# A change to a kernel

A Trainium2 kernel in raw Bass. Each change is traced through the code before it is run; then its result is given, and at the end why.

## The inputs

From the reference program:

~~~python
kernel_name = 'mk_decoder_preln_d1_seqx_r2_9cd521'
~~~

The reference program's inputs, by name, type and shape:

~~~text
x: float32 [2, 2048, 512]
ctx_1024: float32 [2, 77, 512]
mask_BxS2_ik0: int32 [2, 77]
L0_attn_Wq: float32 [1024, 512]
L0_attn_Wk: float32 [1024, 512]
L0_attn_Wv: float32 [1024, 512]
L0_attn_Wo: float32 [512, 1024]
L0_attn_rel_bias: float32 [32, 16]
L0_xattn_Wq: float32 [512, 512]
L0_xattn_bq: float32 [512]
L0_xattn_Wk: float32 [512, 512]
L0_xattn_bk: float32 [512]
L0_xattn_Wv: float32 [512, 512]
L0_xattn_bv: float32 [512]
L0_xattn_Wo: float32 [512, 512]
L0_xattn_bo: float32 [512]
L0_ffn_routing_token: float32 [512]
L0_ffn_gamma_light: float32 [512]
L0_ffn_w1_light: float32 [512, 256]
L0_ffn_b1_light: float32 [256]
L0_ffn_w2_light: float32 [256, 512]
L0_ffn_b2_light: float32 [512]
L0_ffn_gamma_heavy: float32 [512]
L0_ffn_w1_heavy: float32 [512, 2048]
L0_ffn_b1_heavy: float32 [2048]
L0_ffn_w2_heavy: float32 [2048, 512]
L0_ffn_b2_heavy: float32 [512]
~~~

## The kernel

This version passes the check below. Parts that the changes do not touch are left out, as marked.

~~~python
from contextlib import ExitStack
import concourse.bass as bass
from concourse import mybir
F32 = mybir.dt.float32
F32R = mybir.dt.float32r
I32 = mybir.dt.int32
U32 = mybir.dt.uint32
ALU = mybir.AluOpType
ACT = mybir.ActivationFunctionType
AX = mybir.AxisListType
P = 128
NB, S, D = 2, 2048, 512
H, DK = 16, 64
INNER = H * DK
KT = D // P
NT = S // P
# ... lines 17 to 19 left out
QW = 1024
QBLK = S // QW
STEPS = QBLK * NT
NEAR = 3 * P
# ... lines 24 to 27 left out
QUARTER = 128
def near_columns(step):
    qb, kt = divmod(step, NT)
    first = (kt - 1) * P
    a = max(first, qb * QW, 0)
    b = min(first + NEAR, (qb + 1) * QW)
    return (a - qb * QW, b - qb * QW, a - first) if a < b else None
def segments(step):
    qb, kt = divmod(step, NT)
    near = near_columns(step)
    if near is None:
        return [(0, QW, "after" if kt * P < qb * QW else "before")]
# ... lines 40 to 72 left out
def attention(nc, io, scr):
    with ExitStack() as c:
        def sb(name, shape, dt=F32):
            return c.enter_context(nc.sbuf_tensor(name, shape, dt))
        def sem(name):
            return nc.alloc_semaphore(name)
        xn_hi = sb("xn_hi", [P, KT, S], F32R)
        xn_lo = sb("xn_lo", [P, KT, S], F32R)
        stacks = sb("stacks", [P, 2, 4, S], F32R)
        QA, KA, QB, KB = range(4)
        v_head = sb("v_head", [P, 2, NT, DK])
        probs = sb("probs", [P, PT_RING, QW])
        acc = sb("acc", [P, QBLK, QW])
# ... lines 86 to 90 left out
        ctx_out = sb("ctx_out", [P, QBLK, 512])
        sums = sb("sums", [P, QBLK, 512])
        x_in = sb("x_in", [P, 2, D])
        xn = sb("xn", [P, 2, D])
        v_out = sb("v_out", [P, 2, INNER])
        stats = sb("stats", [P, 2, 6])
        moments = sb("moments", [P, 2, 2])
        rstd = sb("rstd", [P, 2, 2])
        expo = sb("expo", [P, 1])
        ident = sb("ident", [P, P])
        ones = sb("ones", [P, DK])
        maxes = sb("maxes", [P, NT, 4])
        max_q = sb("max_q", [P, NT])
        neg_max = sb("neg_max", [P, NT])
        neg_row = sb("neg_row", [NT // 2, 2, P], F32R)
        rb_in = sb("rb_in", [BUCKETS, H])
        bucket = sb("bucket", [BUCKETS, RT])
        rb_t = sb("rb_t", [H, BUCKETS])
        rtab = sb("rtab", [H, RT])
        rconst = sb("rconst", [H, 4])
        wv_in = probs[:, :, :].rearrange("p a (b n) -> p (a b) n", n=1024)
        wv_hi = stacks[:, 1, 0:2, :].rearrange("p a (b n) -> p (a b) n", n=1024)
        wv_lo = stacks[:, 0, 0:2, :].rearrange("p a (b n) -> p (a b) n", n=1024)
        ps = c.enter_context(nc.psum_tensor("ps", [P, 8, 512], F32))
        SC, PV, AUX = 0, 4, 6
# ... lines 116 to 125 stand in the diff
        scr_ctx = scr["ctx"].rearrange("b h e s -> (b h) e s")
        def heads(engine, head):
            head(0, 0, 0, USES_FIRST, N_BEFORE, False)
            with engine.Fori(0, NH // 2 - 1) as j:
                n = j * 2 + 1
                head(n, j, 1, USES_MID, uses_before(n), True)
                head(n + 1, j + 1, 0, USES_MID, uses_before(n + 1), True)
            head(NH - 1, NH // 2 - 1, 1, USES_LAST, uses_before(NH - 1), True)
        @block.gpsimd
        def _(pool):
            pool.memset(ones[:], 1.0)
            pool.memset(expo[:], -0.5)
            pool.memset(ident[:], 0.0).then_inc(s["zeros"], 1)
            for side in range(2):
                pool.memset(stacks[0:64, side, QB, :].bitcast(F32), 0.0)
                pool.memset(stacks[0:64, side, KB, :].bitcast(F32), 0.0).then_inc(s["zeros"], 1)
            pool.wait_ge(s["zeros"], 3)
            for side in range(2):
                pool.memset(stacks[0:1, side, KB, :].bitcast(F32), 1.0)
            pool.affine_select(out=ident[:], in_=ident[:], compare_op=ALU.not_equal, fill=1.0, base=0,
                               pattern=[[-1, P]], channel_multiplier=1).then_inc(s["const_ready"], 1)
            def split_w(m):
                pool.wait_ge(s["w_hi"], m + 1)
                pool.tensor_tensor(w_lo[:], w_in[:], w_hi[:].bitcast(F32), ALU.subtract).then_inc(s["w_split"], 1)
            split_w(0)
            with pool.Fori(0, NB) as b:
# ... lines 152 to 156 left out
            def head(n, k, side, uses, base, carry):
                for st in range(STEPS):
                    qb, kt = divmod(st, NT)
                    if st == FIRST_MAX and uses is not USES_LAST:
                        split_w(n + 2)
                    if kt == 0:
                        continue
                    pool.wait_ge(s["exped"], n * STEPS + st + 1)
                    pr = probs[:, st % PT_RING, :]
                    if kt == 1:
                        if carry:
                            pool.wait_ge(s["sum_out"], 2 * n + qb - 1)
                        pool.tensor_tensor(acc[:, qb, :], probs[:, (st - 1) % PT_RING, :], pr, ALU.add).then_inc(s["summed"], 2)
                    else:
                        pool.wait_ge(s["summed"], n * STEPS + st)
                        pool.tensor_tensor(acc[:, qb, :], acc[:, qb, :], pr, ALU.add).then_inc(s["summed"], 1)
            heads(pool, head)
        @block.sync
        def _(sp):
            sp.dma_start(rb_in[:], io["rel_bias"]).then_inc(s["consts_in"], 16)
            sp.dma_start(bucket[:], io["bucket"]).then_inc(s["consts_in"], 16)
# ... lines 178 to 213 stand in the diff
                sp.dma_start(near_bias[:, side, :], scr["near"][h]).then_inc(s["near_in"][side], 16)
                sp.dma_start(far_bias[:, side, :], scr["rconst"][h].partition_broadcast(P)).then_inc(s["far_in"][side], 16)
                sp.wait_ge(s["w_split"], m + 1)
                sp.dma_start(w_in[:], io["wqk"][h_next]).then_inc(s["w_in"], 16)
            def dup(m, side, tb):
                cols = slice(tb * 512, (tb + 1) * 512)
                sp.wait_ge(s["evac_q"], 4 * m + tb + 1)
                sp.dma_start(stacks[64:128, side, QB, cols].bitcast(F32), stacks[0:64, side, QA, cols].bitcast(F32)).then_inc(s["dup"], 16)
                sp.wait_ge(s["evac_k"], 4 * m + tb + 1)
                sp.dma_start(stacks[0:64, side, KA, cols].bitcast(F32), stacks[64:128, side, KA, cols].bitcast(F32)).then_inc(s["dup"], 16)
            def guard(m, side, half):
                sp.wait_ge(s["neg_ready"], 2 * m + half + 1)
                sp.dma_start(stacks[0:1, side, QB, half * QW:(half + 1) * QW].bitcast(F32).rearrange("o (t p) -> o t p", p=P),
                             neg_row[:, half, :].bitcast(F32)).then_inc(s["neg_in"], 16)
            def store_ctx(n, qb):
                sp.wait_ge(s["ctx"], 2 * n + qb + 1)
                for half in range(2):
                    q0 = qb * QW + half * 512
                    sp.dma_start(scr_ctx[n, :, q0:q0 + 512], ctx_out[64 * half:64 * half + 64, qb, :]).then_inc(s["ctx_stored"][qb], 16)
            def head(n, h, h_next, side, prep=True, carry=True, reload=False):
# ... lines 234 to 241 left out
                if reload:
                    sp.wait_ge(s["evac_lo"], 4 * (n + 2))
                    sp.dma_start(xn_hi[:].bitcast(F32), scr["xn"][0]).then_inc(s["xn_loaded"], 16)
                    sp.dma_start(xn_lo[:].bitcast(F32), scr["xn"][1]).then_inc(s["xn_loaded"], 16)
# ... lines 246 to 250 left out
                if reload:
                    sp.wait_ge(s["xn_loaded"], 32)
                sp.sem_inc(s["xn_ready"], 1)
# ... lines 254 to 258 left out
            with sp.Fori(0, H // 2 - 2) as j:
# ... lines 260 to 265 left out
            with sp.Fori(0, H // 2 - 1) as j:
# ... lines 267 to 272 left out
            for qb in range(QBLK):
                sp.wait_ge(s["ctx_stored"][qb], NH * 32 + 1)
            sp.wait_ge(s["w_in"], 16 * (NH + 1))
        @block.tensor
        def _(pe):
# ... lines 278 to 280 left out
            w, xs = (w_hi, w_lo), (xn_hi, xn_lo)
            TERMS = [(k, i, j) for k in range(KT) for i, j in ((0, 0), (0, 1), (1, 0))]
            PIECE = len(TERMS) // (2 * SPOTS)
            with pe.Fori(0, NB) as b:
                def turn(t):
                    g = b * NT + t
                    pe.wait_ge(s["xn"], g + 1)
                    if t >= 2:
                        pe.wait_ge(s["xlo"], g - 1)
                    for k in range(KT):
                        mm = pe.transpose(ps[:, t % 2, k * P:(k + 1) * P], xn[:, t % 2, k * P:(k + 1) * P], ident[:])
                    mm.then_inc(s["turned"], 1)
                def values(t):
                    g = b * NT + t
                    pe.wait_ge(s["xlo"], g + 1)
                    if t == 0:
                        pe.wait_ge(s["wv_lo"], 1)
                    for half in range(2):
                        v = 2 * t + half
                        if v >= 4:
                            pe.wait_ge(s["vout"], b * (2 * NT) + v - 3)
# ... lines 302 to 311 left out
            def use(u, base, n, m, side, piece=None):
# ... lines 313 to 316 left out
                if kind == "proj":
                    if arg == 0 and piece in (None, 0):
                        pe.wait_ge(s["xn_ready"], m + 1)
# ... lines 320 to 337 left out
                else:
                    of = n - arg
                    pe.wait_ge(s["summed"], of * STEPS + NT * (arg + 1))
                    pe.matmul(out[0:64, :], ones[:], acc[:, arg, 0:512], start=True, stop=True)
                    pe.matmul(out[64:128, :], ones[:], acc[:, arg, 512:1024], start=True, stop=True).then_inc(s["aux"], 1)
            def scores(n, side, st, half, carry):
                qb, kt = divmod(st, NT)
                if half == 0:
                    if kt == 0:
                        pe.wait_ge(s["neg_in"], 16 * (2 * n + qb + 1))
                    if st >= 2 or carry:
                        pe.wait_ge(s["exped"], n * STEPS + st - 1)
                keys = slice(kt * P, (kt + 1) * P)
                q = slice(qb * QW + half * 512, qb * QW + half * 512 + 512)
# ... lines 352 to 356 left out
            def value(n, k, side, st, carry):
                qb, kt = divmod(st, NT)
# ... lines 359 to 361 left out
                if kt == 0 and carry:
                    pe.wait_ge(s["ctx"], 2 * n + qb - 1)
                for half in range(2):
                    mm = pe.matmul(ps[64 * half:64 * half + 64, PV + qb, :], v_head[:, side, kt, :],
# ... lines 366 to 386 left out
                    spare(st, 2)
            pe.wait_ge(s["vout"], NB * 2 * NT)
            for u in USES_BEFORE:
                use(u, 0, 0, 0, 0)
            heads(pe, head)
            for st in range(STEPS - LAG, STEPS):
                value(NH - 1, None, 1, st, True)
            use(("sum", 1, 0, 0, 0, 1, 0), uses_before(NH - 1) + len(USES_LAST), NH, None, None)
        @block.scalar
        def _(act):
            act.wait_ge(s["bias_mm"], 1)
            act.copy(rtab[:], ps[0:H, AUX, :]).then_inc(s["bias_table"], 1)
            def split_w(m):
                act.wait_ge(s["w_in"], 16 * (m + 1))
                act.copy(w_hi[:], w_in[:]).then_inc(s["w_hi"], 1)
            split_w(0)
            act.wait_ge(s["wv_in"], 16)
            act.copy(wv_hi, wv_in).then_inc(s["wv_hi"], 1)
            with act.Fori(0, NB) as b:
# ... lines 406 to 426 stand in the diff
                cols = slice(tb * 512, (tb + 1) * 512)
                act.wait_ge(s["aux"], base + i + 1)
                act.copy(stacks[0:64, side, QA, cols], out[0:64, :]).then_inc(s["evac_q"], 1)
                act.copy(stacks[64:128, side, KA, cols], out[64:128, :]).then_inc(s["evac_k"], 1)
            def sums_out(i, bank, base, arg):
                act.wait_ge(s["aux"], base + i + 1)
                act.copy(sums[:, arg, :], ps[:, AUX + bank, :]).then_inc(s["sum_out"], 1)
            for u in USES_BEFORE:
                if u[0] == "proj":
                    proj_hi(u, 0, 0, 0)
            split_w(1)
            def head(n, k, side, uses, base, carry):
                for st in range(STEPS):
                    act.wait_ge(s["scored"], n * STEPS + st + 1)
                    if st == 0:
                        act.wait_ge(s["far_in"][side], k * 16 + 16)
                    if st in NEAR_STEPS:
                        act.wait_ge(s["biased"], n * len(NEAR_STEPS) + NEAR_STEPS.index(st) + 1)
                    if st >= PT_RING or carry:
# ... lines 446 to 448 left out
                    for a, z, which in segments(st):
                        bias = {"before": far_bias[:, side, 1:2], "after": far_bias[:, side, 0:1], "near": 0.0}[which]
                        ins = act.activation(probs[:, st % PT_RING, a:z], sc[:, a:z], ACT.Exp, bias=bias)
# ... lines 452 to 462 left out
        def _(dve):
# ... lines 464 to 466 left out
            dve.tensor_reduce(rconst[:, 2:3], rb_t[:], AX.X, ALU.max).then_inc(s["bias_table"], 1)
            dve.wait_ge(s["wv_hi"], 1)
            dve.tensor_tensor(wv_lo, wv_in, wv_hi.bitcast(F32), ALU.subtract).then_inc(s["wv_lo"], 1)
            with dve.Fori(0, NB) as b:
                def stat(t):
                    g = b * NT + t
                    dve.wait_ge(s["x_in"][t % 2], b * (8 * NT) + 16 * (t // 2 + 1))
                    dve.bn_stats(stats[:, t % 2, :], x_in[:, t % 2, :]).then_inc(s["stat"], 1)
                    dve.wait_ge(s["stat"], g + 1)
                    dve.sem_inc(s["held"], 1)
                    dve.bn_aggr(moments[:, t % 2, :], stats[:, t % 2, :]).then_inc(s["moment"], 1)
                    dve.wait_ge(s["moment"], g + 1)
                    dve.tensor_scalar(rstd[:, t % 2, 0:1], moments[:, t % 2, 1:2], EPS, None, ALU.add).then_inc(s["rstd1"], 1)
                def norm(t):
# ... lines 481 to 484 left out
                    dve.tensor_scalar(xn[:, t % 2, :], x_in[:, t % 2, :], moments[:, t % 2, 0:1], rstd[:, t % 2, 1:2],
                                      ALU.subtract, ALU.mult).then_inc(s["xn"], 1)
                def lo(t):
                    g = b * NT + t
                    dve.wait_ge(s["xhi"], g + 1)
                    dve.tensor_tensor(xn_lo[:, :, t * P:(t + 1) * P], ps[:, t % 2, :].rearrange("p (k n) -> p k n", k=KT),
                                      xn_hi[:, :, t * P:(t + 1) * P].bitcast(F32), ALU.subtract).then_inc(s["xlo"], 1)
# ... lines 492 to 500 left out
            def use(u, base, n, m, side, k):
                kind, arg, step, spot, i, bank, prior = u
                out = ps[:, AUX + bank, :]
                if kind == "sum":
                    dve.wait_ge(s["sum_out"], 2 * (n - arg) + arg + 1)
                    dve.sem_inc(s["aux_free"], 1)
                    return
                dve.wait_ge(s["aux"], base + i + 1)
                if kind == "proj":
                    cols = slice(arg * 512, (arg + 1) * 512)
                    dve.wait_ge(s["evac_k"], 4 * m + arg + 1)
                    dve.tensor_tensor(stacks[64:128, side, QA, cols], out[0:64, :], stacks[0:64, side, QA, cols].bitcast(F32), ALU.subtract)
                    dve.tensor_tensor(stacks[64:128, side, KB, cols], out[64:128, :], stacks[64:128, side, KA, cols].bitcast(F32),
                                      ALU.subtract).then_inc(s["evac_lo"], 1)
                    dve.wait_ge(s["evac_lo"], 4 * m + arg + 1)
                    dve.sem_inc(s["aux_free"], 1)
                elif kind == "max":
                    qt, kc = divmod(arg, 4)
                    dve.tensor_reduce(maxes[:, qt, kc:kc + 1], out, AX.X, ALU.max).then_inc(s["aux_free"], 1)
                    if arg % (MAX_CHUNKS // 2) == MAX_CHUNKS // 2 - 1:
                        half = arg // (MAX_CHUNKS // 2)
                        q = slice(half * 8, half * 8 + 8)
                        dve.wait_ge(s["aux_free"], base + i + 1)
                        dve.tensor_reduce(max_q[:, q], maxes[:, q, :], AX.X, ALU.max).then_inc(s["neg1"], 1)
# ... lines 525 to 527 left out
                        dve.tensor_scalar(neg_max[:, q], max_q[:, q], -1.0, far_bias[:, side, 2:3], ALU.mult, ALU.subtract).then_inc(s["turn_in"], 1)
                else:
                    dve.tensor_copy(neg_row[:, arg, :], out[0:NT // 2, 0:P]).then_inc(s["neg_ready"], 1)
                    dve.wait_ge(s["neg_ready"], 2 * (m if arg == 0 else n) + arg + 1)
                    dve.sem_inc(s["aux_free"], 1)
            def reciprocals(n, qb, piece):
                cols = slice(piece * QUARTER, (piece + 1) * QUARTER)
                dve.reciprocal(sums[:, qb, cols], sums[:, qb, cols]).then_inc(s["recip"], 1)
            def context(n, qb, carry):
                dve.wait_ge(s["recip"], 8 * n + 4 * qb + 4)
                dve.wait_ge(s["pved"], n * STEPS + NT * (qb + 1))
                if carry:
                    dve.wait_ge(s["ctx_stored"][qb], n * 32 + 1)
                dve.tensor_tensor(ctx_out[:, qb, :], ps[:, PV + qb, :], sums[:, qb, :], ALU.mult).then_inc(s["ctx"], 1)
            for u in USES_BEFORE:
                use(u, 0, 0, 0, 0, 0)
            def head(n, k, side, uses, base, carry):
                for st in range(STEPS):
                    near = near_columns(st)
                    if near:
# ... lines 548 to 552 left out
                        dve.tensor_tensor(sc, sc, near_bias[:, side, j0:j0 + z - a], ALU.add).then_inc(s["biased"], 1)
# ... lines 554 to 556 left out
                    for qb in range(QBLK):
                        if qb == 1 and not carry:
                            continue
                        piece = st - SUM_OF[qb] - 1
                        if 0 <= piece < 4:
                            reciprocals(n - qb, qb, piece)
                        if piece == 4:
                            context(n - qb, qb, carry)
# ... lines 565 to 571 left out
def all_of(s):
    return [x for v in s.values() for x in (v if isinstance(v, tuple) else (v,))]
TB = 4
NTILES = NB * NT
NBLK = NTILES // TB
# ... lines 577 to 583 left out
def middle(nc, io, scr, out):
    with ExitStack() as c:
        def sb(name, shape, dt=F32):
            return c.enter_context(nc.sbuf_tensor("m_" + name, shape, dt))
        def sem(name):
            return nc.alloc_semaphore("m_" + name)
# ... lines 590 to 604 left out
        ctx = sb("ctx", [P, 2, INNER // P, P])
# ... lines 606 to 625 left out
        ps = c.enter_context(nc.psum_tensor("m_ps", [P, 8, 512], F32))
        scores_ps = ps[:, 0:3, :].rearrange("p a n -> p (a n)")[:, 0:CH * CL]
        TP, WO, PV, W1, TURN, WO2, Q2, W2, ROWS = 3, 5, 6, 7, 6, 5, 7, 6, 5
        s = {n: sem(n) for n in """const weights_kv weights_1 weights_2 k2mm k2 k2_kept v2mm v2 v2_now wo x1 xb1 st1 mo1 ep1 pw1 xn1 tr1
            turned1 q2mm q2 emm e1 mx e2 ex sm rc p tp pt o2mm o2 w2mm x2 xb2 st2 mo2 ep2 pw2 xn3 ss sq1 sq2 dot r3 rt turned3
            gmm gelu ymm y w1 mask1 zero held held_pe held_pool s_stored""".split()}
        for n in ("ctx_in", "x_in", "y_stored", "r3_stored"):
            s[n] = (sem(n + "0"), sem(n + "1"))
# ... lines 634 to 636 left out
        scr_ctx = scr["ctx"].rearrange("b h e s -> b (h e) s").rearrange("b (k p) (t s) -> b t p k s", p=P, s=P)
        scr_r3 = scr["r3"].rearrange("(j p) d -> j p d", p=P)
# ... lines 639 to 648 left out
        def iterations(engine, iteration):
            for j in range(AGES):
                iteration(j, j, lambda age, j=j: age <= j)
            with engine.Fori(1, NBLK) as i:
# ... lines 653 to 657 left out
        def _(sp):
# ... lines 659 to 663 left out
            for t in range(2):
                sp.dma_start(ctx[:, t, :, :], scr_ctx[0, t]).then_inc(s["ctx_in"][t], 16)
                sp.dma_start(x[:, t, :], rows_in[t]).then_inc(s["x_in"][t], 16)
# ... lines 667 to 674 left out
            def iteration(j, a, here, last=False):
                side = a % 2
                if here(0) and not last:
                    sp.wait_ge(s["wo"], j + 1)
                    sp.dma_start(ctx[:, side, :, :], scr_ctx[(j + 2) // NT, (j + 2) % NT]).then_inc(s["ctx_in"][side], 16)
                if here(2):
                    sp.wait_ge(s["r3"], j - 1)
                    sp.dma_start(scr_r3[j - 2], r3[:, side, :]).then_inc(s["r3_stored"][side], 16)
                    if a == 1:
                        sp.dma_start(scr["s"][(j - 5) // TB], sdot[:]).then_inc(s["s_stored"], 16)
                    sp.wait_ge(s["xb2"], j - 1)
                if here(0) and not last:
                    sp.dma_start(x[:, (a + 2) % 4, :], rows_in[j + 2]).then_inc(s["x_in"][side], 16)
# ... lines 688 to 692 left out
            with sp.Fori(1, NBLK - 1) as i:
# ... lines 694 to 702 left out
        def _(pool):
# ... lines 704 to 710 left out
            for b in range(NB):
                pool.wait_ge(s["k2"], b + 1)
                for m in range(CM):
                    keys = k2[:, b, m, :].rearrange("p (h c) -> p h c", c=CL)
                    ins = pool.tensor_tensor(keys, keys, keep[:, b, :].unsqueeze(1).to_broadcast([P, HPT, CL]), ALU.mult)
# ... lines 716 to 718 left out
            def iteration(j, a, here):
                if a == 2 and here(2):
                    pool.wait_ge(s["v2"], NB)
                    if known(j - 2):
                        pool.wait_ge(s["o2mm"], j - 2)
                        pool.sem_inc(s["held_pool"], 1)
                    pool.tensor_copy(v2_now[:], v2[:, (j - 2) // NT, :]).then_inc(s["v2_now"], 1)
                if here(0):
# ... lines 727 to 730 left out
                    pool.tensor_tensor(xb[:, a, :], x[:, a, :], bo[:], ALU.add).then_inc(s["xb1"], 1)
                if here(2):
# ... lines 733 to 736 left out
                    pool.tensor_tensor(xb[:, (a + 2) % 4, :], x[:, (a + 2) % 4, :], b2[:], ALU.add).then_inc(s["xb2"], 1)
            iterations(pool, iteration)
        @block.tensor
        def _(pe):
# ... lines 741 to 757 left out
            def iteration(j, a, here):
                if here(1):
# ... lines 760 to 762 left out
                    batch = (j - 1) // NT
                    for m in range(CM):
                        at, end = m * HPT * CL, (m + 1) * HPT * CL
                        cuts = [at] + [n for n in (512, 1024) if at < n < end] + [end]
                        for lo, hi in zip(cuts, cuts[1:]):
                            mm = pe.matmul(scores_ps[:, lo:hi], q2[:, m, :], k2[:, batch, m, lo - at:hi - at], start=True, stop=True)
# ... lines 769 to 777 left out
                if here(0):
# ... lines 779 to 781 left out
                    for k in range(INNER // P):
                        mm = pe.matmul(ps[:, WO, :], ctx[:, a % 2, k, :], wo[:, k, :], start=k == 0, stop=k == INNER // P - 1)
# ... lines 784 to 852 left out
        def _(act):
            act.wait_ge(s["weights_kv"], N_KV)
            act.wait_ge(s["zero"], 1)
            for b in range(NB):
                act.wait_ge(s["k2mm"], b + 1)
                for m in range(CM):
                    for hh in range(HPT):
                        r = slice(CK * hh, CK * hh + CK)
# ... lines 861 to 863 left out
            def iteration(j, a, here):
# ... lines 865 to 870 left out
                if here(1):
                    act.wait_ge(s["e2"], j)
                    et = e[:, 1 - a % 2, :, :]
                    act.activation(et, et, ACT.Exp, scale=CK ** -0.5).then_inc(s["ex"], 1)
# ... lines 875 to 909 left out
        def _(dve):
# ... lines 911 to 913 left out
            dve.tensor_scalar(drop[:], keep[:], -MASKED, MASKED, ALU.mult, ALU.add).then_inc(s["mask1"], 1)
            for b in range(NB):
                dve.wait_ge(s["v2mm"], b + 1)
                dve.tensor_tensor(v2[:, b, :], ps[0:CL, 4, :], bv[:], ALU.add).then_inc(s["v2"], 1)
            def moments(tile, ring, side, count):
# ... lines 919 to 921 left out
                dve.sem_inc(s["held"], 1)
                dve.bn_aggr(mom[:, side, :], stats[:, side, :]).then_inc(s[mo], 1)
                dve.wait_ge(s[mo], count)
                dve.tensor_scalar(rs[:, side:side + 1], mom[:, side, 1:2], EPS, None, ALU.add).then_inc(s[ep], 1)
            def iteration(j, a, here):
                if here(1):
# ... lines 928 to 931 left out
                    masked = drop[:, (j - 1) // NT, :].unsqueeze(1).to_broadcast([P, CH, CL])
                    dve.tensor_tensor(et, scores_ps.rearrange("p (h c) -> p h c", c=CL), masked, ALU.add).then_inc(s["e1"], 1)
                    dve.wait_ge(s["e1"], j)
                    dve.tensor_reduce(mx[:], et, AX.X, ALU.max).then_inc(s["mx"], 1)
                    dve.wait_ge(s["mx"], j)
                    dve.tensor_tensor(et, et, mx[:].unsqueeze(2).to_broadcast([P, CH, CL]), ALU.subtract).then_inc(s["e2"], 1)
                if here(0):
                    dve.wait_ge(s["wo"], j + 1)
                    dve.wait_ge(s["x_in"][a % 2], (j - a) * 8 + 16 * (a // 2 + 1))
                    dve.tensor_tensor(x[:, a, :], ps[:, WO, :], x[:, a, :], ALU.add).then_inc(s["x1"], 1)
# ... lines 942 to 946 left out
                    dve.tensor_scalar(xn1[:], x[:, a, :], mom[:, 0, 0:1], rs[:, 0:1], ALU.subtract, ALU.mult).then_inc(s["xn1"], 1)
                if here(1):
                    dve.wait_ge(s["ex"], j)
                    dve.tensor_reduce(sm[:], et, AX.X, ALU.add).then_inc(s["sm"], 1)
# ... lines 951 to 953 left out
                    dve.tensor_tensor(et, et, sm[:].unsqueeze(2).to_broadcast([P, CH, CL]), ALU.mult).then_inc(s["p"], 1)
                if here(2):
                    if not here(3):
                        dve.wait_ge(s["weights_2"], N_2)
                        for k in range(KT):
                            ins = dve.tensor_scalar(w1[:, k, :], w1[:, k, :], gamma[:, k:k + 1], None, ALU.mult)
# ... lines 960 to 963 left out
                    dve.tensor_tensor(x[:, ring, :], ps[:, WO2, :], xb[:, ring, :], ALU.add).then_inc(s["x2"], 1)
# ... lines 965 to 967 left out
                    dve.tensor_scalar(xn3[:, a % 2, :], x[:, ring, :], mom[:, 1, 0:1], rs[:, 1:2], ALU.subtract, ALU.mult).then_inc(s["xn3"], 1)
# ... lines 969 to 973 left out
                    dve.tensor_tensor_reduce(junk_v[:], xn3[:, a % 2, :], route[:], 1.0, 0.0, ALU.mult, ALU.add,
                                             sdot[:, ring:ring + 1]).then_inc(s["dot"], 1)
                    dve.wait_ge(s["ss"], j - 1)
                    dve.tensor_scalar(sq[:, 1:2], sq[:, 0:1], 1e-24, None, ALU.max).then_inc(s["sq1"], 1)
                    dve.wait_ge(s["sq2"], j - 1)
                    if known(j - 3):
                        dve.wait_ge(s["r3_stored"][a % 2], stored_before(j - 2, (a + 2) % 4))
                    dve.tensor_scalar(r3[:, a % 2, :], xn3[:, a % 2, :], sq[:, 1:2], float(D) ** 0.5, ALU.mult, ALU.mult).then_inc(s["r3"], 1)
                if here(3):
                    dve.wait_ge(s["ymm"], j - 2)
                    dve.wait_ge(s["xb2"], j - 2)
                    if known(j - 4):
                        dve.wait_ge(s["y_stored"][1 - a % 2], stored_before(j - 3, (a + 1) % 4))
                    dve.tensor_tensor(y[:, 1 - a % 2, :], ps[:, W2, :], xb[:, (a + 1) % 4, :], ALU.add).then_inc(s["y"], 1)
            def stored_before(tile, a):
                return (tile - a % 2) * 8
            iterations(dve, iteration)
    return all_of(s)
HEAVY, NUM_HEAVY = 2048, 512
HM = HEAVY // P
# ... lines 994 to 999 stand in the diff
        def sb(name, shape, dt=F32):
            return c.enter_context(nc.sbuf_tensor("r_" + name, shape, dt))
        def sem(name):
            return nc.alloc_semaphore("r_" + name)
        w1 = sb("w1", [P, KT, HEAVY])
        w2 = sb("w2", [P, HM, D])
        gamma, b1 = sb("gamma", [P, KT]), sb("b1", [P, HM])
        b2 = sb("b2", [P, D])
        places = sb("places", [P, NUM_HEAVY])
        tokens = sb("tokens", [P, NT])
        steps = sb("steps", [P, LEVELS], I32)
        above = sb("above", [P, P])
        s_max = sb("s_max", [P, NB, NT + 1])
        top = sb("top", [P, NB])
        low = sb("low", [P, NB, NT + 1])
        dif, ex = sb("dif", [P, NB, NT]), sb("ex", [P, NB, NT])
        total, logs = sb("total", [P, NB]), sb("logs", [P, NB])
        neg_a = sb("neg_a", [P, NB])
        score, weight = sb("score", [P, NB, NT]), sb("weight", [P, NB, NT])
# ... lines 1019 to 1025 left out
        run, place, zeros = (sb(n, [P, NB, NT]) for n in ("run", "place", "zeros"))
# ... lines 1027 to 1034 left out
        ident, ones = sb("ident", [P, P]), sb("ones", [P, P])
        ps = c.enter_context(nc.psum_tensor("r_ps", [P, 8, 512], F32))
        s = {n: sem(n) for n in """weights const zero s_in m1 m2 m3 gam low dif ex mm total logs neg_a arg kept sc1 sc score w
            bc bcr t1 cnt en en_mm f1 f2 base over mm1 r1 r2 r3s sel mm2 p1 p2 place hot hot_mm picked index
            tr trt gmm g ymm y1 y2 y scattered""".split()}
        for n in ("gathered", "y_in"):
            s[n] = (sem(n + "_0"), sem(n + "_1"))
# ... lines 1042 to 1046 left out
        def spread(ap):
            return ap.unsqueeze(2).to_broadcast([P, NB, NT])
        @block.sync
        def _(sp):
            for b in range(NB):
                sp.dma_start(s_max[:, b, 0:NT].rearrange("p (q t) -> p q t", t=TB),
                             scr["s"].rearrange("(b q) p t -> b p q t", b=NB)[b]).then_inc(s["s_in"], 16)
# ... lines 1054 to 1058 left out
        def _(pool):
            pool.memset(ones[:], 1.0)
            pool.memset(zeros[:], 0.0)
            pool.memset(ident[:], 0.0).then_inc(s["zero"], 1)
            pool.wait_ge(s["zero"], 1)
            pool.affine_select(out=ident[:], in_=ident[:], compare_op=ALU.not_equal, fill=1.0, base=0,
                               pattern=[[-1, P]], channel_multiplier=1).then_inc(s["const"], 1)
            pool.wait_ge(s["m1"], 1)
            pool.partition_all_reduce(s_max[:, :, NT], top[:], P, bass.bass_isa.ReduceOp.max).then_inc(s["m2"], 1)
            for b in range(NB):
                pool.wait_ge(s["index"], b + 1)
                for t in range(HT):
                    pool.indirect_dma_start(r3[:, b, t, :], None, scr["r3"], bass.IndirectOffsetOnAxis(index[b][t][:, 0:1], 0)).then_inc(s["gathered"][b], 16)
                for t in range(HT):
                    pool.indirect_dma_start(y[:, b, t, :], None, out_rows, bass.IndirectOffsetOnAxis(index[b][t][:, 0:1], 0)).then_inc(s["y_in"][b], 16)
            for b in range(NB):
                for t in range(HT):
                    pool.wait_ge(s["y"], HT * b + t + 1)
                    pool.indirect_dma_start(out_rows, bass.IndirectOffsetOnAxis(index[b][t][:, 0:1], 0), y[:, b, t, :], None).then_inc(s["scattered"], 16)
            pool.wait_ge(s["scattered"], 16 * NB * HT)
# ... lines 1079 to 1087 stand in the diff
                    mm = pe.matmul(ps[:, 4 * b + t // 4, (t % 4) * P:(t % 4 + 1) * P],
                                   score[:, b, t:t + 1].to_broadcast([P, P]), ident[:], start=True, stop=True)
                mm.then_inc(s["bc"], 1)
            for lv in range(LEVELS):
                pe.wait_ge(s["en"], lv + 1)
                if lv == 0:
                    pe.wait_ge(s["bcr"], 2)
                pe.matmul(ps[:, 0, 0:NB], ones[:], enough[:], start=True, stop=True).then_inc(s["en_mm"], 1)
            pe.wait_ge(s["over"], 1)
            pe.wait_ge(s["weights"], N_LOADS)
            flat = lambda a: a[:].rearrange("p b t -> p (b t)")
            pe.matmul(ps[:, 1, 0:32], ones[:], flat(over), start=True, stop=True)
            pe.matmul(ps[:, 2, 0:32], ones[:], flat(tie), start=True, stop=True)
            pe.matmul(ps[:, 3, 0:32], above[:], flat(tie), start=True, stop=True).then_inc(s["mm1"], 1)
            pe.wait_ge(s["sel"], 1)
            pe.matmul(ps[:, 4, 0:32], ones[:], flat(pick), start=True, stop=True)
            pe.matmul(ps[:, 5, 0:32], above[:], flat(pick), start=True, stop=True).then_inc(s["mm2"], 1)
            for b in range(NB):
                for t in range(NT):
                    pe.wait_ge(s["hot"], NT * b + t + 1)
# ... lines 1108 to 1118 left out
                        if b:
                            pe.wait_ge(s["y1"], HT * b)
                    if t >= 2:
                        pe.wait_ge(s["trt"], g - 1)
                    for k in range(KT):
                        mm = pe.transpose(ps[:, t % 2, k * P:(k + 1) * P], r3[:, b, t, k * P:(k + 1) * P], ident[:])
                    mm.then_inc(s["tr"], 1)
                pe.wait_ge(s["trt"], HT * (b + 1))
                pe.wait_ge(s["gam"], 1)
                for m in range(HM):
                    if m >= 4:
                        pe.wait_ge(s["g"], HM * b + m - 3)
                    for k in range(KT):
                        mm = pe.matmul(ps[:, 2 + m % 4, :], w1[:, k, m * P:(m + 1) * P], turned[:, k, :], start=k == 0, stop=k == KT - 1)
                    mm.then_inc(s["gmm"], 1)
                pe.wait_ge(s["g"], HM * (b + 1))
                for t in range(HT):
                    for m in range(HM):
                        mm = pe.matmul(ps[:, (6 + t) % 8, :], gelu[:, m, t * P:(t + 1) * P], w2[:, m, :], start=m == 0, stop=m == HM - 1)
                    mm.then_inc(s["ymm"], 1)
# ... lines 1139 to 1149 stand in the diff
                act.wait_ge(s["bc"], b + 1)
                act.copy(rows[:, b, :], ps[:, 4 * b:4 * b + 4, :].rearrange("p a n -> p (a n)")).then_inc(s["bcr"], 1)
            act.wait_ge(s["weights"], N_LOADS)
            for b in range(NB):
                for t in range(HT):
                    act.wait_ge(s["tr"], HT * b + t + 1)
                    act.copy(turned[:, :, t * P:(t + 1) * P], ps[:, t % 2, :].rearrange("p (k n) -> p k n", k=KT)).then_inc(s["trt"], 1)
                for m in range(HM):
                    act.wait_ge(s["gmm"], HM * b + m + 1)
                    act.activation(gelu[:, m, :], ps[:, 2 + m % 4, :], ACT.Gelu, bias=b1[:, m:m + 1]).then_inc(s["g"], 1)
        @block.vector
        def _(dve):
            dve.memset(neg_a[:], 0.0)
            dve.memset(base[:], 0)
# ... lines 1164 to 1178 stand in the diff
            dve.tensor_scalar(dif[:], low[:, :, 0:NT], 0.0, None, ALU.min).then_inc(s["arg"], 1)
            dve.wait_ge(s["arg"], 1)
            dve.tensor_scalar(kept[:], dif[:], LOWEST_EXP * ROUTE_EPS, None, ALU.is_ge).then_inc(s["kept"], 1)
            dve.wait_ge(s["kept"], 2)
            dve.wait_ge(s["sc1"], 1)
            dve.tensor_tensor(score[:], ex[:], kept[:], ALU.mult).then_inc(s["score"], 1)
            dve.wait_ge(s["score"], 1)
            dve.tensor_scalar(weight[:], score[:], -1.0, 1.0, ALU.mult, ALU.add).then_inc(s["w"], 1)
            dve.wait_ge(s["w"], 1)
            dve.wait_ge(s["weights"], N_LOADS)
            dve.tensor_tensor(what[:, :, :, 1], score[:], weight[:], ALU.add)
            for b in range(NB):
                dve.tensor_scalar(what[:, b, :, 0], tokens[:], float(b * S), None, ALU.add)
            for lv in range(LEVELS):
                shift = LEVEL_BITS * (LEVELS - 1 - lv)
                dve.tensor_tensor(level[:], base[:], steps[:, lv:lv + 1].to_broadcast([P, NB]), ALU.bitwise_or).then_inc(s["t1"], 1)
                dve.wait_ge(s["t1"], lv + 1)
                if lv == 0:
                    dve.wait_ge(s["bcr"], NB)
                for b in range(NB):
                    if b or lv:
                        dve.wait_ge(s["cnt"], NB * lv + b)
                    dve.tensor_scalar(hits[:], rows[:, b, :], level[:, b:b + 1].bitcast(F32), 0.0, ALU.is_ge, ALU.add,
# ... lines 1202 to 1205 left out
                dve.tensor_scalar(found[:], ps[:, 0, 0:NB], 0.5, -1.0, ALU.mult, ALU.add).then_inc(s["f1"], 1)
# ... lines 1207 to 1211 left out
            edge = spread(base[:].bitcast(F32))
# ... lines 1213 to 1216 left out
            dve.tensor_reduce(need[:], tot(1), AX.X, ALU.add).then_inc(s["r1"], 1)
            for b in range(NB):
                ins = dve.tensor_tensor_scan(run[:, b, :], ps[:, 2, b * NT:(b + 1) * NT], zeros[:, b, :], 0.0, ALU.add, ALU.add)
            ins.then_inc(s["r1"], 1)
            dve.wait_ge(s["r1"], 2)
            dve.tensor_tensor(place[:], run[:], tot(2), ALU.subtract).then_inc(s["r2"], 1)
            dve.wait_ge(s["r2"], 1)
            dve.tensor_tensor(run[:], place[:], tot(3), ALU.add).then_inc(s["r2"], 1)
            dve.wait_ge(s["r2"], 2)
            dve.tensor_tensor(place[:], run[:], spread(need[:]), ALU.add).then_inc(s["r3s"], 1)
# ... lines 1227 to 1229 left out
            dve.tensor_tensor(place[:], run[:], tie[:], ALU.mult).then_inc(s["r3s"], 1)
            dve.wait_ge(s["r3s"], 3)
            dve.tensor_tensor(pick[:], place[:], over[:], ALU.add).then_inc(s["sel"], 1)
            dve.wait_ge(s["sel"], 1)
            dve.wait_ge(s["mm2"], 1)
            for b in range(NB):
                ins = dve.tensor_tensor_scan(run[:, b, :], ps[:, 4, b * NT:(b + 1) * NT], zeros[:, b, :], 1.0, ALU.add, ALU.add)
            ins.then_inc(s["p1"], 1)
            dve.wait_ge(s["p1"], 1)
            dve.tensor_tensor(place[:], run[:], tot(4), ALU.subtract).then_inc(s["p1"], 1)
            dve.wait_ge(s["p1"], 2)
            dve.tensor_tensor(run[:], place[:], tot(5), ALU.add).then_inc(s["p1"], 1)
            dve.wait_ge(s["p1"], 3)
            dve.tensor_tensor(place[:], run[:], pick[:], ALU.mult).then_inc(s["p2"], 1)
            dve.wait_ge(s["p2"], 1)
            dve.tensor_scalar(run[:], place[:], -1.0, None, ALU.add).then_inc(s["place"], 1)
# ... lines 1246 to 1258 left out
            for k in range(KT):
                ins = dve.tensor_scalar(w1[:, k, :], w1[:, k, :], gamma[:, k:k + 1], None, ALU.mult)
            ins.then_inc(s["gam"], 1)
            for b in range(NB):
                dve.wait_ge(s["y_in"][b], 16 * HT)
                for t in range(HT):
                    g = HT * b + t + 1
                    dve.wait_ge(s["ymm"], g)
                    dve.tensor_tensor(r3[:, b, t, :], ps[:, (6 + t) % 8, :], b2[:], ALU.add).then_inc(s["y1"], 1)
                    dve.wait_ge(s["y1"], g)
                    dve.scalar_tensor_tensor(y[:, b, t, :], r3[:, b, t, :], picked[:, b, t, 1:2], y[:, b, t, :], ALU.mult, ALU.add).then_inc(s["y"], 1)
# ... lines 1270 to 1272 left out
def program(nc, io, out):
    scr = {}
    index = [[nc.alloc_sbuf_tensor(f"index{b}{t}", [P, 1], I32) for t in range(HT)] for b in range(NB)]
    rt = nc.dram_tensor("scr_rtab", (H, RT), F32, kind="Internal")
    scr["rtab_h"] = rt
    scr["rtab"] = rt.ap()
    scr["rconst"] = nc.dram_tensor("scr_rconst", (H, 4), F32, kind="Internal").ap()
    scr["near"] = nc.dram_tensor("scr_near", (H, P, NEAR), F32, kind="Internal").ap()
    scr["v"] = nc.dram_tensor("scr_v", (NB, H, P, NT, DK), F32, kind="Internal").ap()
    scr["xn"] = nc.dram_tensor("scr_xn", (2, P, KT, S), F32, kind="Internal").ap()
    scr["ctx"] = nc.dram_tensor("scr_ctx", (NB, H, DK, S), F32, kind="Internal").ap()
    clear(nc, attention(nc, io, scr))
    scr["r3"] = nc.dram_tensor("scr_r3", (NB * S, D), F32, kind="Internal").ap()
    scr["s"] = nc.dram_tensor("scr_s", (NBLK, P, TB), F32, kind="Internal").ap()
    clear(nc, middle(nc, io, scr, out))
    routed(nc, io, scr, out, index)
def kernel(**inputs):
# ... lines 1290 to 1295 left out
    wq = a["L0_attn_Wq"].reshape(H, DK, KT, P)
    wk = a["L0_attn_Wk"].reshape(H, DK, KT, P)
    arrays = {
# ... lines 1299 to 1321 left out
        "above": np.triu(np.ones((P, P), np.float32), 1),
# ... lines 1323 to 1347 left out
~~~

## The check

Each version is built for the chip and then run in the instruction-level simulator with its race detector on. The run must end, and the outputs must be finite and agree with the reference within bounds. A version can fail by a data race, a semaphore race, a deadlock, NaN or inf, wrong values, a read of memory that it has not written, or a refusal by the build. The simulator fills memory that was never written with NaN and refuses most reads of bytes that still belong to an earlier tile.

## Change 1, to the kernel above

~~~diff
--- before.py
+++ after.py
@@ -116,10 +116,11 @@
         names = """const_ready consts_in bias_table bias_mm bias_stored wv_in wv_hi wv_lo stat
             moment rstd1 rstd2 xn turned xhi xlo vps vout w_in w_hi w_split aux aux_free
             evac_q evac_k evac_lo dup scored biased exped summed pved turn_in neg1 neg_ready neg_in near_tab held
-            sum_out recip ctx zeros xn_stored xn_free xn_loaded xn_ready""".split()
+            sum_out recip ctx zeros xn_loaded xn_ready""".split()
         s = {n: sem("a_" + n) for n in names}
         for n in ("x_in", "vstored", "v_in", "near_in", "far_in", "ctx_stored"):
             s[n] = (sem(f"a_{n}_0"), sem(f"a_{n}_1"))
+        s["xn_stored"] = tuple(sem(f"a_xn_stored_{q}") for q in range(NT // 4))
         block = c.enter_context(nc.Block())
         x_rows = io["x"].rearrange("b (t p) d -> (b t) p d", p=P)
         scr_v = scr["v"].rearrange("b h p t e -> (b h) p t e")
@@ -178,36 +179,32 @@
             sp.dma_start(rb_t[:], io["rel_bias_t"]).then_inc(s["consts_in"], 16)
             sp.dma_start(wv_in, io["wv"]).then_inc(s["wv_in"], 16)
             sp.dma_start(w_in[:], io["wqk"][0]).then_inc(s["w_in"], 16)
-            sp.sem_inc(s["xn_free"], 1)
-            for qb in range(QBLK):
-                sp.sem_inc(s["ctx_stored"][qb], 1)
+            for n in s["ctx_stored"] + s["xn_stored"] + s["vstored"]:
+                sp.sem_inc(n, 1)
+            def store_rows(group):
+                cols = slice(group * 512, (group + 1) * 512)
+                sp.wait_ge(s["xlo"], group * 4 + 4)
+                sp.dma_start(scr["xn"][0][:, :, cols], xn_hi[:, :, cols].bitcast(F32)).then_inc(s["xn_stored"][group], 16)
+                sp.dma_start(scr["xn"][1][:, :, cols], xn_lo[:, :, cols].bitcast(F32)).then_inc(s["xn_stored"][group], 16)
             def norms(b, batch):
-                for t in range(NT + 2):
-                    if t < NT:
-                        if b or t >= 2:
-                            sp.wait_ge(s["xn"], b * NT + t - 1)
-                        sp.dma_start(x_in[:, t % 2, :], x_rows[batch * NT + t]).then_inc(s["x_in"][t % 2], 16)
-                    if t >= 2:
-                        sp.wait_ge(s["vout"], (b * NT + t - 1) * 2)
-                        sp.dma_start(scr["v"][batch, :, :, t - 2, :].rearrange("h p e -> p h e"),
-                                     v_out[:, t % 2, :].rearrange("p (h e) -> p h e", e=DK)).then_inc(s["vstored"][t % 2], 16)
-                    if b == 0 and t >= 4 and t % 4 == 1:
-                        cols = slice((t // 4 - 1) * 512, t // 4 * 512)
-                        sp.wait_ge(s["xlo"], t // 4 * 4)
-                        sp.dma_start(scr["xn"][0][:, :, cols], xn_hi[:, :, cols].bitcast(F32)).then_inc(s["xn_stored"], 16)
-                        sp.dma_start(scr["xn"][1][:, :, cols], xn_lo[:, :, cols].bitcast(F32)).then_inc(s["xn_stored"], 16)
+                for t in range(NT):
+                    if b or t >= 2:
+                        sp.wait_ge(s["xn"], b * NT + t - 1)
+                    sp.dma_start(x_in[:, t % 2, :], x_rows[batch * NT + t]).then_inc(s["x_in"][t % 2], 16)
+                    if b == 0 and t % 4 == 2 and t > 2:
+                        store_rows(t // 4 - 1)
+                    if b == 1 and t == 1:
+                        store_rows(NT // 4 - 1)
             norms(0, 1)
             sp.wait_ge(s["bias_table"], 3)
             sp.dma_start(scr["rtab"], rtab[:]).then_inc(s["bias_stored"], 16)
             sp.dma_start(scr["rconst"], rconst[:]).then_inc(s["bias_stored"], 16)
             sp.wait_ge(s["bias_stored"], 32)
             sp.dma_start(scr["near"], bass.AP(scr["rtab_h"], P - 1, [[RT, H], [-1, P], [1, NEAR]])).then_inc(s["near_tab"], 16)
-            sp.wait_ge(s["xn_stored"], 128)
-            sp.sem_inc(s["xn_free"], 1)
             norms(1, 0)
             sp.wait_ge(s["near_tab"], 16)
             for side in range(2):
-                sp.wait_ge(s["vstored"][side], NB * 16 * NT // 2)
+                sp.wait_ge(s["vstored"][side], NB * 16 * NT // 2 + 1)
             sp.sem_inc(s["xn_ready"], 2)
             def prep_loads(m, h, h_next, side):
                 sp.dma_start(v_head[:, side, :, :], scr_v[m]).then_inc(s["v_in"][side], 16)
@@ -406,21 +403,25 @@
                 def hi(t):
                     g = b * NT + t
                     act.wait_ge(s["turned"], g + 1)
-                    if t == 0:
-                        act.wait_ge(s["xn_free"], b + 1)
+                    if t % 4 == 0:
+                        act.wait_ge(s["xn_stored"][t // 4], b * 32 + 1)
                     act.copy(xn_hi[:, :, t * P:(t + 1) * P], ps[:, t % 2, :].rearrange("p (k n) -> p k n", k=KT)).then_inc(s["xhi"], 1)
                 def vout(t):
                     g = b * NT + t
-                    if t >= 2:
-                        act.wait_ge(s["vstored"][t % 2], b * (8 * NT) + 16 * (t // 2))
+                    act.wait_ge(s["vstored"][t % 2], b * (8 * NT) + 16 * (t // 2) + 1)
                     for half in range(2):
                         act.wait_ge(s["vps"], 2 * g + half + 1)
                         act.copy(v_out[:, t % 2, half * 512:(half + 1) * 512], ps[:, 2 + (2 * t + half) % 4, :]).then_inc(s["vout"], 1)
+                def store(t):
+                    act.wait_ge(s["vout"], (b * NT + t) * 2 + 2)
+                    act.dma_start(scr["v"][1 - b, :, :, t, :].rearrange("h p e -> p h e"),
+                                  v_out[:, t % 2, :].rearrange("p (h e) -> p h e", e=DK)).then_inc(s["vstored"][t % 2], 16)
                 for t in range(NT + 1):
                     if t < NT:
                         hi(t)
                     if t >= 1:
                         vout(t - 1)
+                        store(t - 1)
             def proj_hi(u, base, m, side):
                 kind, tb, step, spot, i, bank, prior = u
                 out = ps[:, AUX + bank, :]
@@ -994,6 +995,7 @@
 HT = NUM_HEAVY // P
 N_ITERS, K_ROUTE, ROUTE_EPS = 50, 8.0, 0.1
 LOWEST_EXP = -87.33654
+UNROLL = 5
 LEVEL_BITS, LEVELS = 6, 5
 def routed(nc, io, scr, out, index):
     with ExitStack() as c:
@@ -1079,9 +1081,10 @@
         @block.tensor
         def _(pe):
             pe.wait_ge(s["const"], 1)
-            with pe.Fori(0, N_ITERS) as i:
-                pe.wait_ge(s["ex"], i + 1)
-                pe.matmul(ps[:, 0, 0:NB * NT], ones[:], ex[:].rearrange("p b t -> p (b t)"), start=True, stop=True).then_inc(s["mm"], 1)
+            with pe.Fori(0, N_ITERS // UNROLL) as r:
+                for i in (r * UNROLL + u for u in range(UNROLL)):
+                    pe.wait_ge(s["ex"], i + 1)
+                    pe.matmul(ps[:, 0, 0:NB * NT], ones[:], ex[:].rearrange("p b t -> p (b t)"), start=True, stop=True).then_inc(s["mm"], 1)
             pe.wait_ge(s["score"], 1)
             for b in range(NB):
                 for t in range(NT):
@@ -1139,11 +1142,12 @@
         @block.scalar
         def _(act):
             act.preload_act_table_set("natural_log_exp_and_others")
-            with act.Fori(0, N_ITERS) as i:
-                act.wait_ge(s["dif"], i + 1)
-                act.activation(ex[:], dif[:], ACT.Exp, scale=1.0 / ROUTE_EPS).then_inc(s["ex"], 1)
-                act.wait_ge(s["total"], i + 1)
-                act.activation(logs[:], total[:], ACT.Ln, scale=1.0 / K_ROUTE).then_inc(s["logs"], 1)
+            with act.Fori(0, N_ITERS // UNROLL) as r:
+                for i in (r * UNROLL + u for u in range(UNROLL)):
+                    act.wait_ge(s["dif"], i + 1)
+                    act.activation(ex[:], dif[:], ACT.Exp, scale=1.0 / ROUTE_EPS).then_inc(s["ex"], 1)
+                    act.wait_ge(s["total"], i + 1)
+                    act.activation(logs[:], total[:], ACT.Ln, scale=1.0 / K_ROUTE).then_inc(s["logs"], 1)
             act.wait_ge(s["arg"], 1)
             act.activation(ex[:], dif[:], ACT.Exp, scale=1.0 / ROUTE_EPS).then_inc(s["sc1"], 1)
             for b in range(NB):
@@ -1164,15 +1168,16 @@
             dve.wait_ge(s["s_in"], 32)
             dve.tensor_reduce(top[:], s_max[:, :, 0:NT], AX.X, ALU.max).then_inc(s["m1"], 1)
             dve.wait_ge(s["m2"], 1)
-            with dve.Fori(0, N_ITERS) as i:
-                dve.tensor_tensor(low[:], s_max[:], neg_a[:].unsqueeze(2).to_broadcast([P, NB, NT + 1]), ALU.min).then_inc(s["low"], 1)
-                dve.wait_ge(s["low"], i + 1)
-                dve.tensor_tensor(dif[:], low[:, :, 0:NT], spread(low[:, :, NT]), ALU.subtract).then_inc(s["dif"], 1)
-                dve.wait_ge(s["mm"], i + 1)
-                dve.tensor_reduce(total[:], ps[:, 0, 0:NB * NT].rearrange("p (b t) -> p b t", b=NB), AX.X, ALU.add).then_inc(s["total"], 1)
-                dve.wait_ge(s["logs"], i + 1)
-                dve.scalar_tensor_tensor(neg_a[:], logs[:], ROUTE_EPS, low[:, :, NT], ALU.mult, ALU.add).then_inc(s["neg_a"], 1)
-                dve.wait_ge(s["neg_a"], i + 1)
+            with dve.Fori(0, N_ITERS // UNROLL) as r:
+                for i in (r * UNROLL + u for u in range(UNROLL)):
+                    dve.tensor_tensor(low[:], s_max[:], neg_a[:].unsqueeze(2).to_broadcast([P, NB, NT + 1]), ALU.min).then_inc(s["low"], 1)
+                    dve.wait_ge(s["low"], i + 1)
+                    dve.tensor_tensor(dif[:], low[:, :, 0:NT], spread(low[:, :, NT]), ALU.subtract).then_inc(s["dif"], 1)
+                    dve.wait_ge(s["mm"], i + 1)
+                    dve.tensor_reduce(total[:], ps[:, 0, 0:NB * NT].rearrange("p (b t) -> p b t", b=NB), AX.X, ALU.add).then_inc(s["total"], 1)
+                    dve.wait_ge(s["logs"], i + 1)
+                    dve.scalar_tensor_tensor(neg_a[:], logs[:], ROUTE_EPS, low[:, :, NT], ALU.mult, ALU.add).then_inc(s["neg_a"], 1)
+                    dve.wait_ge(s["neg_a"], i + 1)
                 dve.sem_inc(s["m3"], 1)
             dve.tensor_tensor(low[:, :, 0:NT], s_max[:, :, 0:NT], spread(neg_a[:]), ALU.subtract).then_inc(s["kept"], 1)
             dve.wait_ge(s["kept"], 1)
~~~

### Trace

1. Hunks in order.
 - Names: `xn_stored` and `xn_free` leave the list. `s["xn_stored"]` becomes a tuple of NT // 4 = 4 semaphores.
 - Sync: one `sem_inc` on each of `ctx_stored`, `xn_stored`, `vstored`. New `store_rows`. `norms` loses the `v_out` stores, and the wait on 128 goes. The final `vstored` wait gains 1.
 - Scalar: `hi` waits per group, `vout` waits on every trip, and new `store(t)` issues the `scr["v"]` DMA.
 - Routed: `UNROLL = 5`. Loops on tensor, scalar and vector become 10 trips of 5, over `ex`, `dif`, `low`, `total`, `logs`, `neg_a` and `ps` bank 0.

2. Names. `s["ctx_stored"] + s["xn_stored"] + s["vstored"]` joins tuples of 2, 4 and 2. `all_of` expands any tuple, so the clear covers all four new semaphores. No printed line uses `xn_free` any longer. The attention part grows by two semaphores net. The printed names sum to 60 + 68 + 58 = 186.

3. `xn_stored` counts. In `norms(0, 1)`, `t % 4 == 2 and t > 2` holds at t = 6, 10, 14, giving groups 0, 1, 2 with waits `xlo` >= 4, 8, 12. Group 3 goes at b = 1, t = 1 with `xlo` >= 16. Each group gets 1 + 16 + 16 = 33. Scalar waits `b * 32 + 1`: 1 for b = 0, 33 for b = 1. Can two DMAs on one semaphore meet 33 early? 33 is the whole total, so both must have landed. Can the value 1 be met by a DMA increment? The DMAs of group g need `xlo` from all four of its tiles, which need `xhi`, which follow the scalar wait at `t % 4 == 0`. Only the `sem_inc` can meet it.

4. Overwriting `xn_hi` and `xn_lo` in batch trip 1. Scalar tile 0 waits group 0 at 33, tile 4 group 1, tile 12 group 3; tiles 13 to 15 follow in program order. Vector's `lo(t)` writes `xn_lo` only after `xhi` >= g + 1, so it inherits the same wait. Does a tensor-engine read of trip 0 remain open? Scalar's `hi(0)` of trip 1 waits `turned` >= 17. The transpose behind it is issued in a later trip of the tensor loop, and matmuls complete in program order by the TensorE page of the Trainium skill. Those reads are finished.

5. Removed block: `sp.wait_ge(s["xn_stored"], 128)` also protected the later reload, which reads `scr["xn"]`. Sync now never waits on `xn_stored`. Is the reload ordered after the stores? Scalar waits 33 on all four groups in trip 1, the last at tile 12, before issuing `store(14)` and `store(15)`. Sync then waits `vstored[0]` and `vstored[1]` at 257 before it runs any head. The order is carried transitively, and `evac_lo` adds another path.

6. `v_out` ring. `vout(t)` waits `b * 128 + 16 * (t // 2) + 1`.
 - b = 0, t = 0 and t = 1: value 1, from sync's `sem_inc`; no store of that side has been issued yet.
 - t = 2: 17, after `store(0)`.
 - t = 15: 16 * 7 + 1 = 113 on side 1, after seven stores.
 - b = 1, t = 0: 129, after eight stores.
 Each side has one DMA in flight, so each threshold needs the complete prior store. The final total is 1 + 2 * 8 * 16 = 257, and `NB * 16 * NT // 2 + 1` is 257.

7. `store(t)` reads what scalar copies just wrote. Its wait `(b * NT + t) * 2 + 2` covers both halves: tile 0 needs 2, tile 15 of trip 1 needs 64, matching 2 increments per tile. So the DMA starts after the writes complete, not merely after issue. The DMA is issued from ACT, a legal HWDGE issuer by the DMA page, plain fp32 to fp32. The row `1 - b` gives batch 1 then 0, matching `norms(0, 1)` and `norms(1, 0)`. The range is 0 to 1, in bounds. Whether the loop variable accepts a reversed subtraction is a builder question; printed code already forms expressions such as `j * 2 + 1` and dynamic indices such as `scr_v[m]`. Nothing printed contradicts it.

8. Circular waits? Sync at t = 6 has issued loads 0 to 6 before waiting on `lo(3)`; at t = 14 it has issued 0 to 14 before waiting on `lo(11)`. Neither needs a later load unless vector looks four tiles ahead, which its order of `norm`, `stat` and `lo` does not do. Between trips sync waits `bias_table` 3, from early scalar and vector work. Scalar at trip 1 tile 0 needs group 0, already issued. Tile 12 needs group 3, issued after `x_in` load 1 of trip 1, whose `xlo` >= 16 belongs wholly to trip 0. Scalar's store waits only its own copies. No cycle.

9. Loads. `x_in` slot t % 2 is refilled after `xn` >= b * 16 + t - 1, meaning tile t - 2 is normalised. Trip 1 t = 0 needs 15, covering tile 14. Vector's thresholds are untouched. Did the removed `vout` waits protect anything else on sync? The head's loads come after `vstored` at 257, which implies every `vout`. `near` and `rtab` keep their own waits.

10. Unrolled loops. r = 0 gives i = 0 to 4, r = 5 gives 25 to 29, r = 9 gives 45 to 49; all 50 appear on all three engines. Seam i to i + 1: vector waits `neg_a` >= i + 1 before rewriting `low`. `dif` is rewritten after `logs` >= i + 1, downstream of the Exp that read it. `ex` is rewritten after the next `dif`, downstream of `mm`. Bank 0 is rewritten only after `total` was read. `total` is rewritten after Ln completed; `logs` after `neg_a`, which read it. Every pair is closed within the iteration, so no back edge was needed.

11. The context line `dve.sem_inc(s["m3"], 1)` keeps its indentation, so it sits in the `with` and outside the `for`. It now fires 10 times rather than 50. Does anything wait on `m3`? No printed line does; the printed pool code waits on `m1`. It reads as an instruction after the last wait of the body, and it remains there for each r. Some routed lines are left out, so an unseen waiter cannot be excluded but is not assumed.

12. Weighing. The riskiest new access is the reload read of `scr["xn"]` with sync's own wait removed. It closes through `act.wait_ge(s["xn_stored"][t // 4], b * 32 + 1)` and then sync's wait for 257 on both `vstored`. Next is the `v_out` rewrite, closed by the exact per-side thresholds. The residual doubt is the `1 - b` index and an unseen `m3` waiter. The forecast is a pass.

Verdict before the run: it passes the check (chance of passing: 88 in 100).

### Result

The version passed the check.

## Why change 1 passed

A near version failed with a data race:

~~~text
RaceCondition: Single-core race (core 0)
WRITE(v_out) without proper synchronization with prior op READ(v_out) that updates a_vstored_0 to 128, but this WRITE only waited on a_vstored_0 >= 112. The prior op is SDMA packets on HWDGE queue of Activation (qActDynamicHW) engines 0,1,2,3,4,5,6,7,8,9,10,11,12,13,14,15 (#14 on engine 0).
[cut]
~~~

From that version to this one:

~~~diff
--- before.py
+++ after.py
@@ -180,5 +180,5 @@
             sp.dma_start(wv_in, io["wv"]).then_inc(s["wv_in"], 16)
             sp.dma_start(w_in[:], io["wqk"][0]).then_inc(s["w_in"], 16)
-            for n in s["ctx_stored"] + s["xn_stored"]:
+            for n in s["ctx_stored"] + s["xn_stored"] + s["vstored"]:
                 sp.sem_inc(n, 1)
             def store_rows(group):
@@ -205,5 +205,5 @@
             sp.wait_ge(s["near_tab"], 16)
             for side in range(2):
-                sp.wait_ge(s["vstored"][side], NB * 16 * NT // 2)
+                sp.wait_ge(s["vstored"][side], NB * 16 * NT // 2 + 1)
             sp.sem_inc(s["xn_ready"], 2)
             def prep_loads(m, h, h_next, side):
@@ -409,6 +409,5 @@
                 def vout(t):
                     g = b * NT + t
-                    if t >= 2:
-                        act.wait_ge(s["vstored"][t % 2], b * (8 * NT) + 16 * (t // 2))
+                    act.wait_ge(s["vstored"][t % 2], b * (8 * NT) + 16 * (t // 2) + 1)
                     for half in range(2):
                         act.wait_ge(s["vps"], 2 * g + half + 1)
~~~

The likeliest break is the seam between the two trips of scalar's `Fori(0, NB)`, where `v_out` slot 0 is refilled. `store(14)` of the first trip is a DMA that reads the slot and only signals `vstored[0]`. Its issue, even from scalar's own queue, does not finish its read. The rule, from the DMA page of the Trainium skill, is that only the full completion count shows a DMA done.

In this version `vout(0)` of the second trip waits `b * (8 * NT) + 16 * (t // 2) + 1` = 129. That is one from sync's `sem_inc` plus eight stores of 16. The offset lets the unconditional wait use 1 in the first trip, where nothing was stored yet.

The near version kept `if t >= 2`, so tiles 0 and 1 of the second trip waited on no store. Scalar's last wait on `a_vstored_0` was 16 * 7 = 112, at tile 14. The message says the same: the prior read updates it to 128, while the write "only waited on a_vstored_0 >= 112".

In the kernel before the change the same guard stood. Sync issued every `v_out` store before the last `xn_stored` DMAs, waited for 128 there, then raised `xn_free`, which `hi(0)` awaited. That is likely what ordered the seam. The change removes it and moves the stores to the Activation queue.

On a chip. No chip run of this version is shown, and a pass in the simulator leaves that open.

The trace in hindsight. The forecast was right. Step 6 decided it: it computed 129 for the second trip's tile 0 "after eight stores", the exact bound the near version lacked. Step 12 ranked this access second, behind the reload of `scr["xn"]`, whose chain in step 5 also holds.

Step 2 is false in "60 + 68 + 58 = 186". The routed names are 53 plus two pairs, 57, so the sum is 185.

The result settles that the builder takes the `1 - b` index, left open in step 7, and that no left-out line needs 50 increments of `m3`, left open in step 11.

To carry over. When a DMA store moves to another queue and an old cross-queue wait is removed, check the first reuse of each ring slot in the second trip of the loop: a guard such as `t >= 2` skips it, and where a wait on the store's own semaphore is to order that reuse, it must reach the full count of that slot's last store of the previous trip.
